# A change to a kernel

A Trainium2 kernel in raw Bass. Each change is traced through the code before it is run; then its result is given, and at the end why.

## The inputs

From the reference program:

~~~python
kernel_name = 'mk_dlrm_tower_d1_rec_r8_35d7d6'
~~~

The reference program's inputs, by name, type and shape:

~~~text
r_dense_t: float32 [512, 256]
ids: int32 [512, 26]
tbl_0: float32 [1000, 64]
tbl_1: float32 [1000, 64]
tbl_2: float32 [1000, 64]
tbl_3: float32 [1000, 64]
tbl_4: float32 [125000, 64]
tbl_5: float32 [1250, 64]
tbl_6: float32 [12500, 64]
tbl_7: float32 [12500, 64]
tbl_8: float32 [1250, 64]
tbl_9: float32 [1250, 64]
tbl_10: float32 [1000, 64]
tbl_11: float32 [125000, 64]
tbl_12: float32 [12500, 64]
tbl_13: float32 [1000, 64]
tbl_14: float32 [1250, 64]
tbl_15: float32 [1250, 64]
tbl_16: float32 [1250, 64]
tbl_17: float32 [125000, 64]
tbl_18: float32 [12500, 64]
tbl_19: float32 [1000, 64]
tbl_20: float32 [1250, 64]
tbl_21: float32 [1250, 64]
tbl_22: float32 [12500, 64]
tbl_23: float32 [1000, 64]
tbl_24: float32 [12500, 64]
tbl_25: float32 [12500, 64]
W_top1: float32 [768, 512]
b_top1: float32 [512]
W_top2: float32 [512, 256]
b_top2: float32 [256]
W_top3: float32 [256, 1]
L0_rec_Wd: float32 [128, 256]
L0_rec_gd: float32 [128]
L0_rec_bd: float32 [128]
L0_rec_Ws: float32 [128, 64]
L0_rec_gs: float32 [128]
L0_rec_bs: float32 [128]
L0_rec_Wsi: float32 [32, 26]
L0_rec_gsi: float32 [32]
L0_rec_bsi: float32 [32]
L0_rec_Wl: float32 [512, 528]
L0_rec_gl: float32 [512]
L0_rec_bl: float32 [512]
~~~

## The kernel

This version passes the check below. Parts that the changes do not touch are left out, as marked.

~~~python
from contextlib import ExitStack
import concourse.bass as bass
import numpy as np
from concourse import mybir
P = 128
BATCH, N_SPARSE, D_SPARSE, D_DENSE = 512, 26, 64, 256
E, PROJ, MAXD, DIMS_IN_USE = 128, 32, 512, 384
H1, H2 = 512, 256
EPS = 1e-5
QUARTERS = 4
QB = BATCH // QUARTERS
UNITS = 8
UB = QB // UNITS
TILES = QB * N_SPARSE // P
PERIOD = TILES // 2
BLOCK = 4
GROUPS = QB // BLOCK
BT = BLOCK * PROJ
BW = BT + BLOCK + 1
HALVES = 2
HB = UB // BLOCK // HALVES
KD = D_DENSE // P
KZ = DIMS_IN_USE // P
KTOP = KZ + KD
K1, K2 = H1 // P, H2 // P
XROWS = 2 * PROJ + 2
QT = P // PROJ
COLUMN_TILES = PROJ // QT
PAIR_TILES = COLUMN_TILES // 2
RELAY = 2
# ... lines 31 to 33 left out
def segments():
    out, col = [], 0
    for u in range(UNITS // 2):
        segs = []
        lo, hi = UB * u, UB * (u + 1)
        for t in range(PERIOD):
            first = max(lo, t * P // N_SPARSE)
# ... lines 41 to 46 left out
CHUNKS = chunk_pairs()
MIX, MIX_COLS = segments()
def pair_rows():
    out = []
    for kt in range(PAIR_TILES):
        for k in range(P):
            p, q = k % PROJ, QT * kt + k // PROJ
            upper = not q < p <= q + PROJ // 2
            out.append((p, q + PROJ // 2 * upper, upper))
    return out
def tower(nc, tables, ids, bases, eye, ws, wsi, owner, gs, bs, dense, wd, gd, bd, wl, wlx, upper, gpq, bpq, fold, foldx, xscale,
# ... lines 58 to 61 left out
    with ctx:
# ... lines 63 to 66 left out
        def sem(name):
            return ctx.enter_context(nc.semaphore(name))
        ids_sb = sb("ids_sb", [P, QUARTERS * TILES], i32)
        bases_sb = sb("bases_sb", [P, QUARTERS * TILES], i32)
        rows_sb = sb("rows_sb", [P, QUARTERS * TILES], i32)
        eye_sb = sb("eye_sb", [P, P])
# ... lines 73 to 93 left out
        tx = sb("tx", [E, 2, UB // BLOCK, BW])
        crossed = sb("crossed", [P, BW, GROUPS])
        pairsT = sb("pairsT", [P, COLUMN_TILES, QB])
        extraT = sb("extraT", [P, QB])
# ... lines 98 to 101 left out
        xstat = sb("xstat", [P, QUARTERS, 6])
        xmv = sb("xmv", [P, QUARTERS, 2])
        xstd = sb("xstd", [P, QUARTERS])
        xrstd = sb("xrstd", [P, QUARTERS])
        xn = sb("xn", [P, QUARTERS, E])
        xT = sb("xT", [E, QUARTERS, BLOCK, GROUPS])
# ... lines 108 to 111 left out
        wl_sb = sb("wl_sb", [P, PAIR_TILES, MAXD])
        wlx_sb = sb("wlx_sb", [PROJ, MAXD])
        wx = sb("wx", [XROWS, MAXD])
        upper_sb = sb("upper_sb", [P, PAIR_TILES], i32)
        gpq_sb = sb("gpq_sb", [P, 2, PAIR_TILES])
        bpq_sb = sb("bpq_sb", [P, 2, PAIR_TILES])
        gg = sb("gg", [P, PAIR_TILES])
        fold_sb = sb("fold_sb", [P, PAIR_TILES, XROWS])
        foldx_sb = sb("foldx_sb", [PROJ, XROWS])
        xscale_sb = sb("xscale_sb", [XROWS, 1])
        w1_sb = sb("w1_sb", [P, KTOP, H1])
        b1_sb = sb("b1_sb", [P, K1])
        w2_sb = sb("w2_sb", [P, K1, H2])
        b2_sb = sb("b2_sb", [P, K2])
        w3_sb = sb("w3_sb", [P, K2])
        gl_sb = sb("gl_sb", [P, KZ])
        bl_sb = sb("bl_sb", [P, KZ])
        wstat = sb("wstat", [P, 6])
        wmv = sb("wmv", [P, 2])
        wstd = sb("wstd", [P, 1])
        wrstd = sb("wrstd", [P, 1])
        zn = sb("zn", [P, DIMS_IN_USE])
        hz = sb("hz", [P, KZ, QB])
        h1 = sb("h1", [P, K1, QB])
        h2 = sb("h2", [P, K2, QB])
        y_all = sb("y_all", [1, QUARTERS, QB])
        pT = bank("pT")
        pY = [bank("pY0"), bank("pY1")]
        pA = [bank("pA0"), bank("pA1")]
        pZ = [bank("pZ0"), bank("pZ1")]
        pW = bank("pW")
# ... lines 143 to 148 left out
        wl_in = sem("wl_in")
# ... lines 150 to 169 left out
        wx_made = sem("wx_made")
        wl_ready = sem("wl_ready")
        gathered = [sem(f"gathered{u}") for u in range(UNITS)]
# ... lines 173 to 178 left out
        yn_ready = sem("yn_ready")
        mixed = sem("mixed")
        y2_ready = sem("y2_ready")
        squared2 = sem("squared2")
        summed2 = sem("summed2")
        std2_ready = sem("std2_ready")
        rstd2_ready = sem("rstd2_ready")
        x_placed = sem("x_placed")
        t_ready = sem("t_ready")
# ... lines 188 to 193 stand in the diff
        link_stats = sem("link_stats")
        link_mean = sem("link_mean")
        link_std = sem("link_std")
        link_rstd = sem("link_rstd")
        z_ready = sem("z_ready")
        z_transposed = sem("z_transposed")
        hz_ready = sem("hz_ready")
        top1_done = sem("top1_done")
# ... lines 202 to 207 stand in the diff
        def after(eng, semaphore, value):
            if not (isinstance(value, int) and value <= 0):
                eng.wait_ge(semaphore, value)
        def run_rounds(eng, step):
            for i in (0, 1):
                for s in range(UNITS):
                    step(i, s)
            with eng.Fori(2, QUARTERS) as i:
                for s in range(UNITS):
                    step(i, s)
            for s in range(LAG_Z):
                step(QUARTERS, s)
        def unit(i, s, lag):
            q, u = (i, s - lag) if s >= lag else (i - 1, s - lag + UNITS)
            if isinstance(i, int) and (q < 0 or q >= QUARTERS):
                return None
            return q, u
# ... lines 225 to 246 stand in the diff
            groups = slice(width * part, width * (part + 1))
            for b4 in samples:
                rows, at = slice(PROJ * b4, PROJ * (b4 + 1)), GROUPS * b4 + width * part
                for j in range(QT):
                    copy(pairsT[PROJ * j:PROJ * (j + 1), :, at:at + width],
                         crossed[rows, PROJ * b4 + j:PROJ * (b4 + 1):QT, groups])
                copy(extraT[0:PROJ, at:at + width], crossed[rows, BT + b4, groups])
                last = copy(extraT[PROJ:2 * PROJ, at:at + width], crossed[rows, BW - 1, groups])
            return last
        @block.gpsimd
        def _(pool):
            pool.wait_ge(rows_ready, 1)
            for q in range(QUARTERS):
                for u in range(UNITS):
                    lo, hi = 2 * CHUNKS[u][0], 2 * CHUNKS[u][1]
                    after(pool, transposed, UNITS * (q - 1) + u + 1)
                    for t in range(lo, hi):
                        c = q * TILES + t
                        nc.gpsimd.indirect_dma_start(
                            emb[:, t, :], None, tables[:, :],
                            bass.IndirectOffsetOnAxis(rows_sb[:, c:c + 1], 0)).then_inc(gathered[u], 16)
        @block.sync
        def _(sp):
            sp.dma_start(ids_sb[:, :], ids).then_inc(ids_in, 16)
            sp.dma_start(bases_sb[:, :], bases).then_inc(ids_in, 16)
            sp.dma_start(dense_sb[:, :, :], dense).then_inc(dense_in, 16)
            sp.dma_start(wd_sb[:, :, :], wd).then_inc(dense_in, 16)
            sp.dma_start(ws_sb[:, :, :], ws).then_inc(ws_in, 16)
            sp.dma_start(eye_sb[:, :], eye).then_inc(ws_in, 16)
            sp.dma_start(wsi_sb[:, :, :], wsi).then_inc(wsi_in, 16)
            sp.dma_start(owner_sb[:, :], owner).then_inc(wsi_in, 16)
            sp.dma_start(gs_sb[:, :], gs).then_inc(gsbs_in, 16)
# ... lines 279 to 297 stand in the diff
            sp.dma_start(bl_sb[:, :], bl).then_inc(top_in, 16)
            for k in range(KTOP):
                sp.dma_start(w1_sb[:, k, :], w1[:, k, :]).then_inc(top_in, 16)
                if k == 2:
                    sp.wait_ge(gathered[4], 16 * 4)
            sp.wait_ge(gathered[5], 16 * 2)
            sp.dma_start(w2_sb[:, :, :], w2).then_inc(top_in, 16)
            sp.dma_start(b2_sb[:, :], b2).then_inc(top_in, 16)
            sp.dma_start(w3_sb[:, :], w3).then_inc(top_in, 16)
            sp.wait_ge(pW_free, QUARTERS + 1)
            sp.dma_start(out, y_all[:, :, :]).then_inc(y_out, 16)
            sp.wait_ge(y_out, 16)
        @block.tensor
        def _(pe):
            def keep_warm(products):
                for _ in range(products):
                    nc.tensor.matmul(pT[:, :], zeros[:, 0:P], zeros[:, :], start=True, stop=True)
            def project_x():
                pe.wait_ge(dense_in, 32)
                for t in range(QUARTERS):
                    for k in range(KD):
                        mm = nc.tensor.matmul(pW[:, E * t:E * (t + 1)], dense_sb[:, k, P * t:P * (t + 1)],
                                              wd_sb[:, k, :], start=k == 0, stop=k == KD - 1)
                mm.then_inc(x_projected, 1)
            def prepare_shift():
                pe.wait_ge(wsi_steps, 3)
                pe.wait_ge(gsbs_in, 32)
                nc.tensor.matmul(pZ[0][:, 0:PROJ], bs_rep[:, :], wsi_sb[0:N_SPARSE, 0, :],
                                 start=True, stop=True).then_inc(shift_made, 1)
            def transpose_x():
                pe.wait_ge(x_normed, 1)
                for t in range(QUARTERS):
                    mm = nc.tensor.transpose(pZ[1][:, P * t:P * (t + 1)], xn[:, t, :], eye_sb[:, :])
                mm.then_inc(x_transposed, 1)
            def sum_x():
                pe.wait_ge(shift_ready, 1)
# ... lines 334 to 345 stand in the diff
                pe.wait_ge(gathered[u], 32 * (hi - lo) * (q + 1))
                after(pe, embT_ready, n)
                for j in range(lo, hi):
                    mm = nc.tensor.transpose(pT[:, P * (j - lo):P * (j - lo + 1)],
                                             emb[:, 2 * j:2 * j + 2, :].rearrange("p t d -> p (t d)"), eye_sb[:, :])
                mm.then_inc(transposed, 1)
            def stage_y(q, u):
                n = UNITS * q + u
                lo, hi = CHUNKS[u]
                pe.wait_ge(embT_ready, n + 1)
                after(pe, yn_ready, n - 1)
                for j in range(hi - lo):
                    mm = nc.tensor.matmul(pY[u % 2][:, 2 * E * j:2 * E * (j + 1)], embT[:, u % 2, P * j:P * (j + 1)],
                                          ws_sb[:, :, :].rearrange("p t e -> p (t e)"), start=True, stop=True)
                mm.then_inc(projected, 1)
            def stage_a(q, u):
                n = UNITS * q + u
                pe.wait_ge(yn_ready, n + 1)
                if isinstance(q, int) and q == 0 and u < len(MIX):
                    pe.wait_ge(mix_ready, u + 1)
                after(pe, y2_ready, n - 1)
                segs = MIX[u % len(MIX)]
                for t, first, count, col in segs:
                    tile = PERIOD * (u // len(MIX)) + t
                    mm = nc.tensor.matmul(
                        pA[u % 2][:, PROJ * first:PROJ * (first + count)], yn[:, tile, :],
                        mix_sb[:, col // PROJ:col // PROJ + count, :].rearrange("p b c -> p (b c)"),
                        start=t == segs[0][0], stop=t == segs[-1][0], skip_group_check=True)
                mm.then_inc(mixed, 1)
            def stage_z(q, u):
                n = UNITS * q + u
                pe.wait_ge(t_ready, n + 1)
                pe.wait_ge(x_placed, n + 1)
                if isinstance(q, int) and n == 0:
                    pe.wait_ge(sx_ready, 1)
                for h in range(HALVES):
                    after(pe, cross_copied, HALVES * (n - 1) + h + 1)
                    for j in range(HB):
                        block_tx = tx[:, u % 2, HB * h + j]
                        mm = nc.tensor.matmul(pZ[h][:, BW * j:BW * (j + 1)], block_tx[:, 0:BT],
# ... lines 386 to 407 stand in the diff
                pe.wait_ge(top_in, TOP_LOADS)
                for c in range(lo, hi):
                    for k in range(KTOP):
                        rhs = hz[:, k, :] if k < KZ else dense_sb[:, k - KZ, bass.ts(q, QB)]
                        mm = nc.tensor.matmul(pW[:, QB * c:QB * (c + 1)], w1_sb[:, k, P * c:P * (c + 1)], rhs,
                                              start=k == 0, stop=k == KTOP - 1)
                if hi == K1:
                    mm.then_inc(top1_done, 1)
            def top2(q):
                pe.wait_ge(h1_ready, q + 1)
                for c in range(K2):
                    for k in range(K1):
                        mm = nc.tensor.matmul(pW[:, QB * c:QB * (c + 1)], w2_sb[:, k, P * c:P * (c + 1)], h1[:, k, :],
                                              start=k == 0, stop=k == K1 - 1)
                mm.then_inc(top2_done, 1)
            def top3(q):
                pe.wait_ge(h2_ready, q + 1)
                for k in range(K2):
                    mm = nc.tensor.matmul(pW[0:1, 0:QB], w3_sb[:, k:k + 1], h2[:, k, :],
                                          start=k == 0, stop=k == K2 - 1)
                mm.then_inc(top3_done, 1)
            def step(i, s):
                first = isinstance(i, int) and i == 0
                if (at := unit(i, s, LAG_Z)):
                    stage_z(*at)
                if not first and (at := unit(i, s, 0)):
# ... lines 434 to 436 left out
                if (at := quarter(i, s, TRANSPOSE)):
                    transpose_z(*at)
                for when, lo, hi in LINKS:
                    if (at := quarter(i, s, when)):
                        link(*at, lo, hi)
                for when, lo, hi in TOP1:
                    if (at := quarter(i, s, when)):
                        top1(*at, lo, hi)
                if (at := quarter(i, s, TOP2)):
                    top2(*at)
                if (at := quarter(i, s, TOP3)):
                    top3(*at)
                if first and s == 0:
                    prepare_shift()
                if first and s == 2:
                    transpose_x()
                if first and s == 3:
# ... lines 454 to 488 stand in the diff
            pe.wait_ge(zeros_ready, 1)
            keep_warm(WARM_START)
            project_x()
            pe.wait_ge(ws_in, 32)
            pe.wait_ge(ws_steps, 3)
            run_rounds(pe, step)
            finish()
        @block.scalar
        def _(act):
            def root_x():
                act.wait_ge(x_stats, 2 * QUARTERS)
                act.activation(xstd[:, :], xmv[:, :, 1], ACT.Sqrt, bias=eps[:, :]).then_inc(x_std, 1)
            def make_sx():
                act.wait_ge(sx_made, 1)
                act.activation(sx[:, :], pZ[0][0:1, :], ACT.Copy).then_inc(sx_ready, 1)
            def scale_wl(k):
                act.wait_ge(gg_ready, 1)
                act.wait_ge(wx_made, 1)
                act.activation(wl_sb[:, k, :], wl_sb[:, k, :], ACT.Copy, scale=gg[:, k:k + 1]).then_inc(wl_ready, 1)
            def copy_embT(q, u):
                n = UNITS * q + u
                w = P * (CHUNKS[u][1] - CHUNKS[u][0])
                act.wait_ge(transposed, n + 1)
                after(act, projected, n - 1)
                act.activation(embT[:, u % 2, 0:w], pT[:, 0:w], ACT.Copy).then_inc(embT_ready, 1)
            def square1(q, u):
                n = UNITS * q + u
                w = 2 * (CHUNKS[u][1] - CHUNKS[u][0])
                act.wait_ge(projected, n + 1)
                after(act, std1_ready, n - 1)
# ... lines 519 to 521 left out
            def root1(q, u):
                n = UNITS * q + u
                w = 2 * (CHUNKS[u][1] - CHUNKS[u][0])
                act.wait_ge(summed1, n + 1)
                after(act, rstd1_ready, n - 1)
                act.activation(std1[:, u % 2, 0:w], ss1[:, u % 2, 0:w], ACT.Sqrt, bias=eps[:, :],
                               scale=1.0 / E).then_inc(std1_ready, 1)
            def square2(q, u):
                n = UNITS * q + u
                act.wait_ge(y2_ready, n + 1)
                after(act, summed2, n - 1)
                act.activation(sq2[:, u % 2], y2[:, u % 2], ACT.Square).then_inc(squared2, 1)
            def root2(q, u):
                n = UNITS * q + u
                act.wait_ge(summed2, n + 1)
                after(act, rstd2_ready, n - 1)
                act.activation(std2[:, u % 2], ss2[:, u % 2], ACT.Sqrt, bias=eps[:, :],
                               scale=1.0 / PROJ).then_inc(std2_ready, 1)
            def copy_cross(q, u):
                n = UNITS * q + u
                for h in range(HALVES):
# ... lines 543 to 548 stand in the diff
                                   ACT.Copy).then_inc(cross_copied, 1)
            def root_link(q):
                act.wait_ge(link_mean, q + 1)
                act.activation(wstd[:, :], wmv[:, 1:2], ACT.Sqrt, bias=eps[:, :]).then_inc(link_std, 1)
            def copy_hz(q):
                act.wait_ge(z_transposed, q + 1)
                act.wait_ge(top_in, TOP_LOADS)
                for k in range(KZ):
                    a = act.activation(hz[:, k, :], pW[:, QB * k:QB * (k + 1)], ACT.Identity, bias=bl_sb[:, k:k + 1],
                                       scale=gl_sb[:, k:k + 1])
                a.then_inc(hz_ready, 1)
            def relu1(q):
                act.wait_ge(top1_done, q + 1)
                for c in range(K1):
                    a = act.activation(h1[:, c, :], pW[:, QB * c:QB * (c + 1)], ACT.Relu, bias=b1_sb[:, c:c + 1])
                a.then_inc(h1_ready, 1)
            def relu2(q):
                act.wait_ge(top2_done, q + 1)
                for c in range(K2):
                    a = act.activation(h2[:, c, :], pW[:, QB * c:QB * (c + 1)], ACT.Relu, bias=b2_sb[:, c:c + 1])
                a.then_inc(h2_ready, 1)
            def step(i, s):
                first = isinstance(i, int) and i == 0
                if (at := unit(i, s, LAG_Y)):
                    copy_embT(*at)
                if first and s == 1:
                    root_x()
                if (at := unit(i, s, LAG_Y2)):
                    square2(*at)
                if (at := unit(i, s, LAG_Z)):
                    copy_cross(*at)
                if (at := unit(i, s, LAG_Y)):
                    square1(*at)
                    root1(*at)
                if first and s == 4:
# ... lines 584 to 589 stand in the diff
                    copy_hz(*at)
                if (at := quarter(i, s, TOP1[-1][0])):
                    relu1(*at)
                if (at := quarter(i, s, TOP2)):
# ... lines 594 to 610 stand in the diff
            act.wait_ge(consts_ready, 1)
            act.activation(std2[:, 0, 0:1], eps[:, :], ACT.Sqrt)
            run_rounds(act, step)
            finish()
        @block.vector
        def _(dve):
            V = nc.vector
            def prepare():
                V.memset(zeros[:, :], 0.0).then_inc(zeros_ready, 1)
                V.memset(ones[:, :], 1.0)
                V.memset(tx[:, :, :, BW - 1:BW], 1.0)
                V.memset(extraT[2 * PROJ:3 * PROJ, :], 1.0).then_inc(relaid, 1)
                V.memset(eps[:, :], EPS).then_inc(consts_ready, 1)
                dve.wait_ge(ids_in, 32)
                V.tensor_tensor(rows_sb[:, :], ids_sb[:, :], bases_sb[:, :], ALU.add).then_inc(rows_ready, 1)
                dve.wait_ge(ws_in, 32)
                V.tensor_reduce(ws_mean[:, :], ws_sb[:, :, :], AX.X, ALU.add).then_inc(ws_steps, 1)
                dve.wait_ge(ws_steps, 1)
                V.tensor_scalar(ws_mean[:, :], ws_mean[:, :], 1.0 / E, None, ALU.mult).then_inc(ws_steps, 1)
                dve.wait_ge(ws_steps, 2)
                V.tensor_tensor(ws_sb[:, :, :], ws_sb[:, :, :], ws_mean[:, :, None].broadcast_to([P, 2, E]),
                                ALU.subtract).then_inc(ws_steps, 1)
            def centre_wsi():
                dve.wait_ge(wsi_in, 32)
                V.tensor_reduce(wsi_mean[:, :], wsi_sb[:, :, :], AX.X, ALU.add).then_inc(wsi_steps, 1)
                dve.wait_ge(wsi_steps, 1)
                V.tensor_scalar(wsi_mean[:, :], wsi_mean[:, :], 1.0 / PROJ, None, ALU.mult).then_inc(wsi_steps, 1)
                dve.wait_ge(wsi_steps, 2)
                V.tensor_tensor(wsi_sb[:, :, :], wsi_sb[:, :, :],
                                wsi_mean[:, :, None].broadcast_to([P, PERIOD, PROJ]), ALU.subtract).then_inc(wsi_steps, 1)
            def spread_mix(u):
                dve.wait_ge(wsi_steps, 3)
                for t, first, count, col in MIX[u]:
                    blocks = slice(col // PROJ, col // PROJ + count)
                    v = V.tensor_tensor(mix_sb[:, blocks, :], wsi_sb[:, t:t + 1, :].broadcast_to([P, count, PROJ]),
                                        owner_sb[:, blocks, None].broadcast_to([P, count, PROJ]), ALU.mult)
                v.then_inc(mix_ready, 1)
            def stats_x():
                dve.wait_ge(x_projected, 1)
                for t in range(QUARTERS):
                    V.bn_stats(xstat[:, t, :], pW[:, E * t:E * (t + 1)]).then_inc(x_stats, 1)
                dve.wait_ge(x_stats, QUARTERS)
                for t in range(QUARTERS):
                    V.bn_aggr(xmv[:, t, :], xstat[:, t, :]).then_inc(x_stats, 1)
            def norm_x():
                dve.wait_ge(x_std, 1)
                V.reciprocal(xrstd[:, :], xstd[:, :]).then_inc(x_rstd, 1)
                dve.wait_ge(x_rstd, 1)
                for t in range(QUARTERS):
                    v = V.tensor_scalar(xn[:, t, :], pW[:, E * t:E * (t + 1)], xmv[:, t, 0:1], xrstd[:, t:t + 1],
                                        ALU.subtract, ALU.mult)
                v.then_inc(x_normed, 1)
            def affine_x():
                dve.wait_ge(gdbd_in, 32)
                dve.wait_ge(x_transposed, 1)
                V.tensor_scalar(xT[:, :, :, :].rearrange("e q b g -> e (q b g)"), pZ[1][:, :], gd_sb[:, :],
                                bd_sb[:, :], ALU.mult, ALU.add).then_inc(x_ready, 1)
            def make_shift():
                dve.wait_ge(shift_made, 1)
                dve.wait_ge(gsbs_in, 32)
                V.tensor_copy(shift[:, :], pZ[0][:, 0:PROJ]).then_inc(shift_ready, 1)
            def fold_link():
                dve.wait_ge(wl_in, 16 * (PAIR_TILES + 7))
                V.tensor_tensor(gg[:, :], gpq_sb[:, 0, :], gpq_sb[:, 1, :], ALU.mult).then_inc(gg_ready, 1)
                V.scalar_tensor_tensor(fold_sb[:, :, XROWS - 1], bpq_sb[:, 0, :], float(E), bpq_sb[:, 1, :],
                                       ALU.mult, ALU.mult).then_inc(fold_ready, 1)
            def scale_link():
                dve.wait_ge(wx_made, 1)
                V.tensor_scalar(wx[:, :], pW[0:XROWS, :], xscale_sb[:, :], None, ALU.mult).then_inc(pW_free, 1)
            def invert1(q, u):
                n = UNITS * q + u
                w = 2 * (CHUNKS[u][1] - CHUNKS[u][0])
                dve.wait_ge(std1_ready, n + 1)
                after(dve, yn_ready, n - 1)
                V.reciprocal(rstd1[:, u % 2, 0:w], std1[:, u % 2, 0:w]).then_inc(rstd1_ready, 1)
            def norm1(q, u):
                n = UNITS * q + u
                lo, hi = 2 * CHUNKS[u][0], 2 * CHUNKS[u][1]
                w = hi - lo
                dve.wait_ge(rstd1_ready, n + 1)
                after(dve, mixed, n - UNITS + 2)
                V.tensor_tensor(yn[:, lo:hi, :], pY[u % 2][:, 0:w * E].rearrange("p (t e) -> p t e", e=E),
                                rstd1[:, u % 2, 0:w, None].broadcast_to([P, w, E]), ALU.mult).then_inc(yn_ready, 1)
            def affine2(q, u):
                n = UNITS * q + u
                dve.wait_ge(mixed, n + 1)
                after(dve, squared2, n - 1)
                after(dve, t_ready, n - 1)
                V.scalar_tensor_tensor(y2[:, u % 2], pA[u % 2][:, :].rearrange("e (b c) -> e b c", c=PROJ),
                                       gs_sb[:, :], shift[:, None, :].broadcast_to([E, UB, PROJ]),
                                       ALU.mult, ALU.add).then_inc(y2_ready, 1)
            def sum2(q, u):
                n = UNITS * q + u
                dve.wait_ge(squared2, n + 1)
                after(dve, std2_ready, n - 1)
                V.tensor_reduce(ss2[:, u % 2], sq2[:, u % 2], AX.X, ALU.add).then_inc(summed2, 1)
            def invert2(q, u):
                n = UNITS * q + u
                dve.wait_ge(std2_ready, n + 1)
                after(dve, t_ready, n - 1)
                V.reciprocal(rstd2[:, u % 2], std2[:, u % 2]).then_inc(rstd2_ready, 1)
            def place_x(q, u):
                n = UNITS * q + u
                after(dve, cross_done, HALVES * (n - 1))
                g = (UB // BLOCK) * u
                V.tensor_copy(tx[:, u % 2, :, BT:BT + BLOCK],
                              xT[:, q, :, g:g + UB // BLOCK].rearrange("e b g -> e g b")
                              if isinstance(q, int) else
                              xT[:, bass.ds(q, 1), :, g:g + UB // BLOCK].rearrange("e o b g -> e (o g) b")
                              ).then_inc(x_placed, 1)
            def norm2(q, u):
                n = UNITS * q + u
                dve.wait_ge(rstd2_ready, n + 1)
                V.tensor_tensor(tx[:, u % 2, :, 0:BT].rearrange("e g (b c) -> e g b c", b=BLOCK),
                                y2[:, u % 2].rearrange("e (g b) c -> e g b c", b=BLOCK),
                                rstd2[:, u % 2].rearrange("e (g b) -> e g b", b=BLOCK)[:, :, :, None]
                                .broadcast_to([E, UB // BLOCK, BLOCK, PROJ]), ALU.mult).then_inc(t_ready, 1)
# ... lines 728 to 737 stand in the diff
                V.copy_predicated(pairsT[:, 0:PAIR_TILES, :],
                                  upper_sb[:, :, None].broadcast_to([P, PAIR_TILES, QB]),
# ... lines 740 to 753 stand in the diff
                y_q = y_all[:, q, :] if isinstance(q, int) else y_all[:, bass.ds(q, 1), :].rearrange("o q b -> o (q b)")
                V.tensor_scalar(y_q, pW[0:1, 0:QB], 1.0, None, ALU.mult).then_inc(pW_free, 1)
            def step(i, s):
                first = isinstance(i, int) and i == 0
                if first and s == 0:
                    stats_x()
# ... lines 760 to 769 stand in the diff
                    affine2(*at)
# ... lines 771 to 776 stand in the diff
                    norm2(*at)
                if (at := unit(i, s, LAG_Y2)):
                    sum2(*at)
                if first and s < len(MIX) - 1:
                    spread_mix(s + 1)
                for when, part, samples in RELAYS:
                    if (at := quarter(i, s, when)):
                        relay_on_dve(*at, part, samples)
                if (at := quarter(i, s, OVERLAY)):
                    overlay(*at)
                if (at := quarter(i, s, LINKED)):
                    link_norm(*at)
                if (at := quarter(i, s, TOP3)):
                    copy_y(*at)
            prepare()
# ... lines 792 to 801 stand in the diff
    from concourse.bass_utils import run_bass_kernel_spmd
    a = {name: np.asarray(value) for name, value in inputs.items()}
    tables = [a[f"tbl_{n}"] for n in range(N_SPARSE)]
    f32 = a["W_top1"].dtype
    starts = np.cumsum([0] + [t.shape[0] for t in tables[:-1]]).astype(np.int32)
    bases = np.tile(starts, BATCH).reshape(QUARTERS * TILES, P).T
    ids = a["ids"].reshape(QUARTERS * TILES, P).T
    ws = np.zeros((P, 2, E), f32)
# ... lines 810 to 812 left out
    for u, segs in enumerate(MIX):
        for t, first, count, col in segs:
            for b in range(count):
                sample = (t * P + np.arange(P)) // N_SPARSE
                owner[:, col // PROJ + b] = sample == UB * u + first + b
    dense = a["r_dense_t"].reshape(QUARTERS, GROUPS, BLOCK, KD, P).transpose(4, 3, 0, 2, 1).reshape(P, KD, BATCH)
    wd = a["L0_rec_Wd"].T.reshape(KD, P, E).transpose(1, 0, 2)
    wl = np.zeros((PAIR_TILES * P, MAXD), f32)
    gpq = np.zeros((2, PAIR_TILES * P), f32)
    bpq = np.zeros((2, PAIR_TILES * P), f32)
    fold = np.zeros((PAIR_TILES * P, XROWS), f32)
    g, b = a["L0_rec_gsi"], a["L0_rec_bsi"]
    for r, (p, q, upper) in enumerate(pair_rows()):
        if not (upper and p == q - PROJ // 2):
            hi, lo = max(p, q), min(p, q)
            wl[r] = a["L0_rec_Wl"][:, (hi + 1) * hi // 2 + lo + 1]
            gpq[:, r] = g[p], g[q]
            bpq[:, r] = b[p], b[q]
            fold[r, PROJ + p], fold[r, PROJ + q] = b[q], b[p]
    upper = np.array([u for _, _, u in pair_rows()], np.int32).reshape(PAIR_TILES, P).T
    wlx = a["L0_rec_Wl"][:, [(p + 1) * p // 2 for p in range(PROJ)]].T
    foldx = np.zeros((PROJ, XROWS), f32)
# ... lines 835 to 839 left out
    arrays = {
        "tables": np.concatenate(tables), "ids": ids, "bases": bases, "eye": np.eye(P, dtype=f32), "ws": ws,
        "wsi": wsi, "owner": owner, "gs": a["L0_rec_gs"][:, None], "bs": a["L0_rec_bs"][None, :], "dense": dense, "wd": wd,
        "gd": a["L0_rec_gd"][:, None], "bd": a["L0_rec_bd"][:, None], "wl": k_tiles(wl), "wlx": wlx, "upper": upper,
        "gpq": gpq.reshape(2, PAIR_TILES, P).transpose(2, 0, 1), "bpq": bpq.reshape(2, PAIR_TILES, P).transpose(2, 0, 1),
        "fold": k_tiles(fold), "foldx": foldx, "xscale": xscale,
        "w1": k_tiles(np.concatenate([a["W_top1"][:DIMS_IN_USE], a["W_top1"][MAXD:]])),
        "b1": k_tiles(a["b_top1"]), "w2": k_tiles(a["W_top2"]), "b2": k_tiles(a["b_top2"]),
        "w3": k_tiles(a["W_top3"])[:, :, 0],
        "gl": k_tiles(a["L0_rec_gl"][:DIMS_IN_USE]), "bl": k_tiles(a["L0_rec_bl"][:DIMS_IN_USE]),
# ... lines 850 to 853 left out
    out = nc.dram_tensor("out_y", (1, QUARTERS, QB), mybir.dt.float32, kind="ExternalOutput").ap()
# ... lines 855 to 857 left out
    return y.reshape(QUARTERS, BLOCK, GROUPS).transpose(0, 2, 1).reshape(BATCH, 1)
~~~

## The check

Each version is built for the chip and then run in the instruction-level simulator with its race detector on. The run must end, and the outputs must be finite and agree with the reference within bounds. A version can fail by a data race, a semaphore race, a deadlock, NaN or inf, wrong values, a read of memory that it has not written, or a refusal by the build. The simulator fills memory that was never written with NaN and refuses most reads of bytes that still belong to an earlier tile.

## Change 1, to the kernel above

~~~diff
--- before.py
+++ after.py
@@ -188,6 +188,7 @@
         cross_done = sem("cross_done")
         cross_copied = sem("cross_copied")
         relaid = sem("relaid")
+        relaid_act = sem("relaid_act")
         extra_ready = sem("extra_ready")
         overlaid = sem("overlaid")
         linked = sem("linked")
@@ -202,6 +203,9 @@
         h1_ready = sem("h1_ready")
         top2_done = sem("top2_done")
         h2_ready = sem("h2_ready")
+        hz_by_dve = sem("hz_by_dve")
+        h1_by_dve = sem("h1_by_dve")
+        h2_by_dve = sem("h2_by_dve")
         top3_done = sem("top3_done")
         pW_free = sem("pW_free")
         y_out = sem("y_out")
@@ -225,22 +229,31 @@
         def quarter(i, s, when):
             if s != when[1] or isinstance(i, int) and not 0 <= i - when[0] < QUARTERS:
                 return None
+            if isinstance(i, int) and i == QUARTERS and when > TRANSPOSE:
+                return None
             return (i - when[0],)
         TOP_LOADS = 16 * (KTOP + 6)
         LAG_Y, LAG_YN, LAG_A, LAG_Y2, LAG_T, LAG_Z = 1, 2, 2, 3, 4, 5
         RELAYS = [((1, 1), 0, (0,)), ((1, 2), 0, (1,)), ((1, 3), 0, (2,)), ((1, 4), 0, (3,)),
-                  ((1, 5), 1, (0, 1)), ((1, 6), 1, (2, 3))]
+                  ((1, 5), 1, (0, 1)), ((1, 6), 1, (2,))]
+        ACT_RELAY = (1, 6), 1, (3,)
         OVERLAY = (1, 6)
         LINKS = [((1, 7), 0, PAIR_TILES // 2), ((2, 0), PAIR_TILES // 2, PAIR_TILES)]
         LINKED = LINKS[-1][0]
         TRANSPOSE = (2, 1)
-        TOP1 = [((2, 2), 0, K1 // 2), ((2, 3), K1 // 2, K1)]
-        TOP2 = (2, 4)
-        TOP3 = (2, 5)
-        WARM_START, WARM_RELAY, WARM_NORM = 5, 3, 1
+        TOP1 = [((2, 2), 0, 1), ((2, 3), 1, 3), ((2, 4), 3, K1)]
+        TOP2 = (2, 5)
+        TOP3 = (2, 6)
+        WARM_START = 4
         LAST = QUARTERS - 1
-        ACT_SAMPLES = (3,)
         TOP1_BANKS, TOP2_BANKS = [*pY, *pA], pZ
+        HZ_ON_ACT = 1
+        def is_last(q):
+            return isinstance(q, int) and q == LAST
+        def link_bank(q):
+            return pT if is_last(q) else pW
+        def hz_bank(q, k):
+            return pW if not is_last(q) else pZ[0] if k < HZ_ON_ACT else pT
         block = ctx.enter_context(nc.Block())
         def relay(copy, part, samples):
             width = GROUPS // RELAY
@@ -279,19 +292,19 @@
             sp.dma_start(bs_rep[:, :], bs.broadcast_to([N_SPARSE, E])).then_inc(gsbs_in, 16)
             sp.dma_start(gd_sb[:, :], gd).then_inc(gdbd_in, 16)
             sp.dma_start(bd_sb[:, :], bd).then_inc(gdbd_in, 16)
-            sp.wait_ge(gathered[0], 16 * 4)
-            sp.dma_start(wl_sb[:, 0, :], wl[:, 0, :]).then_inc(wl_in, 16)
-            sp.dma_start(wl_sb[:, 1, :], wl[:, 1, :]).then_inc(wl_in, 16)
-            sp.dma_start(fold_sb[:, :, :], fold).then_inc(wl_in, 16)
-            sp.wait_ge(gathered[1], 16 * 4)
-            sp.dma_start(wl_sb[:, 2, :], wl[:, 2, :]).then_inc(wl_in, 16)
-            sp.dma_start(wl_sb[:, 3, :], wl[:, 3, :]).then_inc(wl_in, 16)
-            sp.dma_start(wlx_sb[:, :], wlx).then_inc(wl_in, 16)
-            sp.dma_start(upper_sb[:, :], upper).then_inc(wl_in, 16)
             sp.dma_start(gpq_sb[:, :, :], gpq).then_inc(wl_in, 16)
             sp.dma_start(bpq_sb[:, :, :], bpq).then_inc(wl_in, 16)
             sp.dma_start(foldx_sb[:, :], foldx).then_inc(wl_in, 16)
             sp.dma_start(xscale_sb[:, :], xscale).then_inc(wl_in, 16)
+            sp.wait_ge(gathered[0], 16 * 4)
+            sp.dma_start(fold_sb[:, :, :], fold).then_inc(wl_in, 16)
+            sp.dma_start(wl_sb[:, 0, :], wl[:, 0, :]).then_inc(wl_in, 16)
+            sp.dma_start(wl_sb[:, 1, :], wl[:, 1, :]).then_inc(wl_in, 16)
+            sp.dma_start(wl_sb[:, 2, :], wl[:, 2, :]).then_inc(wl_in, 16)
+            sp.wait_ge(gathered[1], 16 * 4)
+            sp.dma_start(wl_sb[:, 3, :], wl[:, 3, :]).then_inc(wl_in, 16)
+            sp.dma_start(wlx_sb[:, :], wlx).then_inc(wl_in, 16)
+            sp.dma_start(upper_sb[:, :], upper).then_inc(wl_in, 16)
             sp.wait_ge(gathered[3], 16 * 4)
             sp.dma_start(b1_sb[:, :], b1).then_inc(top_in, 16)
             sp.dma_start(gl_sb[:, :], gl).then_inc(top_in, 16)
@@ -334,12 +347,13 @@
                 pe.wait_ge(x_ready, 1)
                 nc.tensor.matmul(pZ[0][0:1, :], ones[:, :], xT[:, :, :, :].rearrange("e q b g -> e (q b g)"),
                                  start=True, stop=True).then_inc(sx_made, 1)
-            def prepare_link():
+            def prepare_link(lo, hi):
                 pe.wait_ge(fold_ready, 1)
-                for k in range(PAIR_TILES):
+                for k in range(lo, hi):
                     nc.tensor.matmul(pW[0:XROWS, :], fold_sb[:, k, :], wl_sb[:, k, :], start=k == 0, stop=False)
-                nc.tensor.matmul(pW[0:XROWS, :], foldx_sb[:, :], wlx_sb[:, :],
-                                 start=False, stop=True).then_inc(wx_made, 1)
+                if hi == PAIR_TILES:
+                    nc.tensor.matmul(pW[0:XROWS, :], foldx_sb[:, :], wlx_sb[:, :],
+                                     start=False, stop=True).then_inc(wx_made, 1)
             def stage_t(q, u):
                 n = UNITS * q + u
                 lo, hi = CHUNKS[u]
@@ -386,22 +400,24 @@
                                               block_tx, start=True, stop=True)
                     mm.then_inc(cross_done, 1)
             def link(q, lo, hi):
+                pL = link_bank(q)
                 if lo == 0:
-                    pe.wait_ge(pW_free, q + 1)
+                    if not is_last(q):
+                        pe.wait_ge(pW_free, q + 1)
                     pe.wait_ge(extra_ready, q + 1)
-                    nc.tensor.matmul(pW[:, :], extraT[0:XROWS, :], wx[:, :], start=True, stop=False)
+                    nc.tensor.matmul(pL[:, :], extraT[0:XROWS, :], wx[:, :], start=True, stop=False)
                     if isinstance(q, int) and q == 0:
                         pe.wait_ge(wl_ready, PAIR_TILES)
                     pe.wait_ge(overlaid, q + 1)
                 for k in range(lo, hi):
-                    mm = nc.tensor.matmul(pW[:, :], pairsT[:, k, :], wl_sb[:, k, :], start=False,
+                    mm = nc.tensor.matmul(pL[:, :], pairsT[:, k, :], wl_sb[:, k, :], start=False,
                                           stop=k == PAIR_TILES - 1)
                 if hi == PAIR_TILES:
                     mm.then_inc(linked, 1)
             def transpose_z(q):
                 pe.wait_ge(z_ready, q + 1)
                 for k in range(KZ):
-                    mm = nc.tensor.transpose(pW[:, P * k:P * (k + 1)], zn[:, P * k:P * (k + 1)], eye_sb[:, :])
+                    mm = nc.tensor.transpose(hz_bank(q, k)[:, P * k:P * (k + 1)], zn[:, P * k:P * (k + 1)], eye_sb[:, :])
                 mm.then_inc(z_transposed, 1)
             def top1(q, lo, hi):
                 pe.wait_ge(hz_ready, q + 1)
@@ -454,35 +470,48 @@
                     sum_x()
                 if (at := unit(i, s, LAG_A)):
                     stage_a(*at)
+                if first and s == 3:
+                    prepare_link(0, PAIR_TILES // 2)
                 if first and s == 4:
-                    prepare_link()
+                    prepare_link(PAIR_TILES // 2, PAIR_TILES)
                 if first:
                     stage_t(i, s)
             def finish():
-                top3(LAST - 1)
-                keep_warm(WARM_RELAY)
+                top1(LAST - 1, 0, K1)
                 link(LAST, 0, PAIR_TILES)
                 for c in range(K1):
                     for k in range(KZ, KTOP):
                         nc.tensor.matmul(TOP1_BANKS[c][:, 0:QB], w1_sb[:, k, P * c:P * (c + 1)],
                                          dense_sb[:, k - KZ, QB * LAST:QB * (LAST + 1)], start=k == KZ, stop=False)
-                keep_warm(WARM_NORM)
                 transpose_z(LAST)
-                pe.wait_ge(hz_ready, LAST + 1)
-                for c in range(K1):
-                    for k in range(KZ):
+                top2(LAST - 1)
+                for k in range(KZ):
+                    if k < HZ_ON_ACT:
+                        pe.wait_ge(hz_ready, LAST + k + 1)
+                    else:
+                        pe.wait_ge(hz_by_dve, k - HZ_ON_ACT + 1)
+                    for c in range(K1):
                         mm = nc.tensor.matmul(TOP1_BANKS[c][:, 0:QB], w1_sb[:, k, P * c:P * (c + 1)], hz[:, k, :],
                                               start=False, stop=k == KZ - 1)
-                    mm.then_inc(top1_done, 1)
+                        if k == KZ - 1:
+                            mm.then_inc(top1_done, 1)
+                top3(LAST - 1)
                 for k in range(K1):
-                    pe.wait_ge(h1_ready, LAST + k + 1)
+                    if k % 2 == 0:
+                        pe.wait_ge(h1_ready, LAST + k // 2 + 1)
+                    else:
+                        pe.wait_ge(h1_by_dve, k // 2 + 1)
                     for c in range(K2):
                         mm = nc.tensor.matmul(TOP2_BANKS[c][:, 0:QB], w2_sb[:, k, P * c:P * (c + 1)], h1[:, k, :],
                                               start=k == 0, stop=k == K1 - 1)
                         if k == K1 - 1:
                             mm.then_inc(top2_done, 1)
+                pe.wait_ge(pW_free, LAST + 1)
                 for k in range(K2):
-                    pe.wait_ge(h2_ready, LAST + k + 1)
+                    if k % 2 == 0:
+                        pe.wait_ge(h2_ready, LAST + k // 2 + 1)
+                    else:
+                        pe.wait_ge(h2_by_dve, k // 2 + 1)
                     mm = nc.tensor.matmul(pW[0:1, 0:QB], w3_sb[:, k:k + 1], h2[:, k, :],
                                           start=k == 0, stop=k == K2 - 1)
                 mm.then_inc(top3_done, 1)
@@ -543,6 +572,8 @@
                     act.wait_ge(cross_done, HALVES * n + h + 1)
                     if u % (UNITS // RELAY) == 0 and h == 0:
                         after(act, relaid, RELAY * (q - 1) + u // (UNITS // RELAY) + 2)
+                        if u > 0:
+                            after(act, relaid_act, q)
                     g = (UB // BLOCK) * u + HB * h
                     act.activation(crossed[:, :, g:g + HB].rearrange("p c g -> p g c"),
                                    pZ[h][:, 0:HB * BW].rearrange("p (g c) -> p g c", c=BW),
@@ -584,6 +615,8 @@
                     make_sx()
                 if isinstance(i, int) and i == 1 and s < PAIR_TILES:
                     scale_wl(s)
+                if (at := quarter(i, s, ACT_RELAY[0])):
+                    relay_on_act(*at, *ACT_RELAY[1:])
                 if (at := quarter(i, s, LINKED)):
                     root_link(*at)
                 if (at := quarter(i, s, TRANSPOSE)):
@@ -594,17 +627,23 @@
                     relu2(*at)
                 if (at := unit(i, s, LAG_Y2)):
                     root2(*at)
+            def relay_on_act(q, part, samples):
+                act.wait_ge(cross_copied, HALVES * (UNITS * q + UNITS // RELAY * (part + 1)))
+                relay(lambda to, of: act.activation(to, of, ACT.Copy), part, samples).then_inc(relaid_act, 1)
             def finish():
-                act.wait_ge(linked, LAST)
-                act.wait_ge(cross_copied, HALVES * UNITS * QUARTERS)
-                relay(lambda out, in_: act.activation(out, in_, ACT.Copy), RELAY - 1, ACT_SAMPLES).then_inc(relaid, 1)
+                relay_on_act(LAST, *ACT_RELAY[1:])
+                relu1(LAST - 1)
                 root_link(LAST)
-                copy_hz(LAST)
-                for c in range(K1):
+                act.wait_ge(z_transposed, LAST + 1)
+                for k in range(HZ_ON_ACT):
+                    act.activation(hz[:, k, :], hz_bank(LAST, k)[:, QB * k:QB * (k + 1)], ACT.Identity, bias=bl_sb[:, k:k + 1],
+                                   scale=gl_sb[:, k:k + 1]).then_inc(hz_ready, 1)
+                relu2(LAST - 1)
+                for c in range(0, K1, 2):
                     act.wait_ge(top1_done, LAST + c + 1)
                     act.activation(h1[:, c, :], TOP1_BANKS[c][:, 0:QB], ACT.Relu,
                                    bias=b1_sb[:, c:c + 1]).then_inc(h1_ready, 1)
-                for c in range(K2):
+                for c in range(0, K2, 2):
                     act.wait_ge(top2_done, LAST + c + 1)
                     act.activation(h2[:, c, :], TOP2_BANKS[c][:, 0:QB], ACT.Relu,
                                    bias=b2_sb[:, c:c + 1]).then_inc(h2_ready, 1)
@@ -728,10 +767,11 @@
             def relay_on_dve(q, part, samples):
                 dve.wait_ge(cross_copied, HALVES * (UNITS * q + UNITS // RELAY * (part + 1)))
                 v = relay(V.tensor_copy, part, samples)
-                if samples[-1] == BLOCK - 1 or q is LAST and samples[-1] == ACT_SAMPLES[0] - 1 and part == RELAY - 1:
+                if samples[-1] == (BLOCK if part == 0 else ACT_RELAY[2][0]) - 1:
                     v.then_inc(relaid, 1)
             def overlay(q):
-                dve.wait_ge(relaid, RELAY * (q + 1) + 1 + (q is LAST))
+                dve.wait_ge(relaid_act, q + 1)
+                dve.wait_ge(relaid, RELAY * (q + 1) + 1)
                 V.tensor_copy(extraT[2 * PROJ:2 * PROJ + 1, :],
                               sx[0:1, QB * q:QB * (q + 1)] if isinstance(q, int) else
                               sx[0:1, bass.ts(q, QB)]).then_inc(extra_ready, 1)
@@ -740,14 +780,14 @@
                                   pairsT[:, PAIR_TILES:COLUMN_TILES, :]).then_inc(overlaid, 1)
             def link_norm(q):
                 dve.wait_ge(linked, q + 1)
-                V.bn_stats(wstat[:, :], pW[:, :]).then_inc(link_stats, 1)
+                V.bn_stats(wstat[:, :], link_bank(q)[:, :]).then_inc(link_stats, 1)
                 dve.wait_ge(consts_ready, 1)
                 dve.wait_ge(link_stats, q + 1)
                 V.bn_aggr(wmv[:, :], wstat[:, :]).then_inc(link_mean, 1)
                 dve.wait_ge(link_std, q + 1)
                 V.reciprocal(wrstd[:, :], wstd[:, :]).then_inc(link_rstd, 1)
                 dve.wait_ge(link_rstd, q + 1)
-                V.tensor_scalar(zn[:, :], pW[:, 0:DIMS_IN_USE], wmv[:, 0:1], wrstd[:, :],
+                V.tensor_scalar(zn[:, :], link_bank(q)[:, 0:DIMS_IN_USE], wmv[:, 0:1], wrstd[:, :],
                                 ALU.subtract, ALU.mult).then_inc(z_ready, 1)
             def copy_y(q):
                 dve.wait_ge(top3_done, q + 1)
@@ -760,10 +800,6 @@
                     make_shift()
                 if first and s == 1:
                     norm_x()
-                if first and s == 2:
-                    affine_x()
-                if first and s == 4:
-                    fold_link()
                 if first and s == 5:
                     scale_link()
                 if (at := unit(i, s, LAG_Y2)):
@@ -771,6 +807,9 @@
                 if (at := unit(i, s, LAG_YN)):
                     invert1(*at)
                     norm1(*at)
+                if first and s == 2:
+                    affine_x()
+                    fold_link()
                 if (at := unit(i, s, LAG_T)):
                     invert2(*at)
                     place_x(*at)
@@ -792,10 +831,23 @@
             centre_wsi()
             spread_mix(0)
             run_rounds(dve, step)
-            relay_on_dve(LAST, RELAY - 1, tuple(range(ACT_SAMPLES[0])))
-            copy_y(LAST - 1)
+            for _, part, samples in RELAYS[-2:]:
+                relay_on_dve(LAST, part, samples)
             overlay(LAST)
             link_norm(LAST)
+            dve.wait_ge(z_transposed, LAST + 1)
+            for k in range(HZ_ON_ACT, KZ):
+                V.tensor_scalar(hz[:, k, :], hz_bank(LAST, k)[:, QB * k:QB * (k + 1)], gl_sb[:, k:k + 1], bl_sb[:, k:k + 1],
+                                ALU.mult, ALU.add).then_inc(hz_by_dve, 1)
+            for c in range(1, K1, 2):
+                dve.wait_ge(top1_done, LAST + c + 1)
+                V.tensor_scalar(h1[:, c, :], TOP1_BANKS[c][:, 0:QB], b1_sb[:, c:c + 1], 0.0,
+                                ALU.add, ALU.max).then_inc(h1_by_dve, 1)
+            copy_y(LAST - 1)
+            for c in range(1, K2, 2):
+                dve.wait_ge(top2_done, LAST + c + 1)
+                V.tensor_scalar(h2[:, c, :], TOP2_BANKS[c][:, 0:QB], b2_sb[:, c:c + 1], 0.0,
+                                ALU.add, ALU.max).then_inc(h2_by_dve, 1)
             copy_y(LAST)
 def kernel(**inputs):
     import concourse.bacc as bacc
~~~

### Trace

1. Hunks in order.
- New semaphores `relaid_act`, `hz_by_dve`, `h1_by_dve`, `h2_by_dve`.
- `quarter` drops round `i == QUARTERS` slots later than `TRANSPOSE`. The relay of sample 3, part 1 moves to ACT. TOP1, TOP2 and TOP3 move to (2,2..4), (2,5), (2,6). `link_bank` gives pT and `hz_bank` gives pZ[0] or pT for q=3.
- SP: the `wl_in` loads are reordered.
- PE: `prepare_link` is split over s=3 and s=4. `link` and `transpose_z` use the new banks. `finish` is rewritten.
- ACT: `copy_cross` waits on `relaid_act`, `relay_on_act` is added, `finish` is rewritten.
- DVE: `relaid` condition, `overlay` waits, `link_norm` bank, `affine_x` and `fold_link` placement, new tail.

2. Constants: UB=16, GROUPS=32, PAIR_TILES=4, KZ=3, K1=4, K2=2, LAST=3, relay width 16. Rounds: i=0, 1, Fori 2..3, then i=4 with s=0..4. In round 4, slots (1,1)..(1,4) run for q=3, (2,0) and (2,1) run for q=2, and (2,2)..(2,4) are dropped. So top1(2), relu1(2), top2(2), relu2(2), top3(2) and copy_y(2) fall to the tails, and all six are printed there.

3. `wl_in`: 11 loads, 4+1+3+1+2, against `16 * (PAIR_TILES + 7)` = 176. Only the full count is waited on, so the reordering is harmless. `fold_link` at DVE (0,2) needs `gathered[1]` ≥ 64, which Pool reaches at q=0 because `after(pool, transposed, ...)` is ≤0 there.

4. `prepare_link(0,2)` at (0,3) writes pW after project_x results were read. `norm_x` reads pW at DVE (0,1), and `transpose_x` waited on `x_normed` at (0,2). The group stays open until (0,4). No other round-0 matmul targets pW, since all quarter slots begin at i≥1. `scale_wl` waits on `wx_made`. Closed.

5. `relaid` counts. The memset gives 1. Part 0 increments at samples (3,), since BLOCK−1=3. Part 1 increments at (2,), since 3−1=2. That is two per quarter. `overlay` waits for 2(q+1)+1, which is 3 at q=0 and 9 at q=3. In the tail, the part-0 relay at (4,4) gives 8 and `RELAYS[-2:]` gives 9. `relaid_act` reaches q+1 at (q+1,6), and 4 in `finish`. The counts match.

6. `relay_on_act(q)` reads `crossed` groups 16..31 after `cross_copied` ≥ 16q+16. `copy_cross(q+1, 4)` overwrites them after `relaid_act` ≥ q+1. Closed.

7. Writes of `relay_on_act(q)`. With b4=3 and part=1, `at` = 112, so it writes `pairsT[:, :, 112:128]`, `extraT[0:PROJ, 112:128]` and `extraT[PROJ:2*PROJ, 112:128]`. Earlier accesses to those bytes by other engines:
- overlay(q−1) on DVE: `copy_predicated` reads and writes pairsT.
- link(q−1) on PE: reads `extraT[0:XROWS, :]` and `pairsT[:, k, :]`, at (q,7) and (q+1,0).

The old `finish` had `act.wait_ge(linked, LAST)`, and it is removed. Does something else order these? ACT runs `root_link(q−1)` at (q+1,0), which waits on `link_mean` ≥ q. That follows `link_norm`'s wait on `linked` ≥ q. link(q−1) itself waited on `overlaid`. `relay_on_act(q)` comes later on ACT, at (q+1,6), or in `finish` after (4,0). The chain closes both accesses.

8. PE finish, `top1(2,0,4)` into pW. It waits on `hz_ready` ≥ 3, so copy_hz(2) has read pW. It reads hz, and then `top1_done` reaches 3.

9. `link(3)` into pT.
- Last pT reader: copy_embT(3,7) at ACT (4,0). stage_y(3,7) waits on `embT_ready` ≥ 32 earlier on PE. The call of stage_y is in lines left out.
- `extra_ready` ≥ 4 also follows `relaid_act` ≥ 4, issued on ACT after that copy.
- Skipping `pW_free` is sound, since `wx` was ordered at q=0.

10. Dense matmuls into pY and pA. The last readers are norm1 and affine2, which precede overlay(3) on DVE. The position after link(3) is unchanged.

11. `transpose_z(3)` waits on `z_ready` ≥ 4, so link_norm(3) has finished reading pT. k=0 writes pZ[0][:,0:128]. Its last reader is copy_cross(3,7), closed by `cross_copied` ≥ 64 through the relays and `extra_ready`. k=1 and k=2 write pT[:,128:384]. ACT then reads pZ[0] and DVE reads pT, which are different banks.

12. Writes of hz by ACT and DVE, against top1(2)'s reads of hz. Both wait on `z_transposed` ≥ 4. The Trainium skill, "PSUM — Partial Sum Buffer", states that matmuls start and complete in program order, and top1(2) precedes the transposes. Closed.

13. `top2(2)` waits on `h1_ready` ≥ 3, so relu1(2) has finished reading pW. On ACT the order is relay, relu1(2), root_link(3), hz, relu2(2). After the relay, each wait is met by PE work issued earlier, for root_link(3) through DVE's link_norm(3): top1(2), link(3), transpose_z(3), top2(2). There is no cycle.

14. Tail top1. `hz_ready` ≥ 4 covers k=0, and `hz_by_dve` 1 and 2 cover k=1 and k=2. `top1_done` goes 4..7 for c=0..3, matching waits of LAST+c+1. The h1 writes follow top2(2)'s reads through PE order. ACT reads pY0 and pA0, DVE reads pY1 and pA1. Can a reader of bank c collide with PE? PE writes c+1.. in other banks after the increment, so no.

15. `top3(2)` waits on `h2_ready` ≥ 3, so relu2(2) has read pW. `top3_done` becomes 3, and copy_y(2) reads pW[0:1]. `pW_free` counts: scale_link 1, copy_y(0) 2, copy_y(1) 3, copy_y(2) 4. The wait `LAST + 1` = 4 holds the last top3. copy_y(3) gives 5, which is SP's wait. In the rounds, copy_y(q) at (q+2,6) precedes link(q+1)'s wait of q+2 at (q+2,7), and link(2) needs 3 at (3,7).

16. Tail top2 into pZ[0] and pZ[1].
- ACT's hz read of pZ[0] is closed by `hz_ready` ≥ 4.
- h1 waits: k=0 needs `h1_ready` 4, k=2 needs 5, and k=1 and k=3 need `h1_by_dve` 1 and 2.
- `top2_done` goes 4, 5. ACT writes h2[0] after 4, and DVE writes h2[1] after 5.
- top3(2)'s reads of h2 come earlier on PE.
- DVE's write of h2[1] against relu2(2)'s write: ordered via `h2_ready` ≥ 3, top3(2), `top2_done`.
- DVE's writes of h1[1] and h1[3] against relu1(2): ordered via `h1_ready` ≥ 3.

17. In-round changes. top1 in three pieces opens groups on disjoint pW columns, each complete before the next `start`. relu1 waits on `top1_done` after hi=4. `relay_on_act` sits before relu1 and relu2 in its step and waits only on ACT's own copy at the previous s. overlay at the same (1,6) follows it. At that step DVE runs overlay before copy_y, and PE's top3 needs only relu2 from s=5.

18. `affine_x` now runs after norm1 at (0,2), reading pZ[1]. `unit(0,2,2)` is (0,0), and it needs `std1_ready` from ACT (0,1). PE's `transpose_x` at (0,2) needs only `x_normed`. stage_a(0,0) follows it and needs `yn_ready`, which norm1 gives first. PE at (0,3) waits on `fold_ready`, and DVE reaches it without later PE work.

19. Operands. The new `tensor_scalar` calls take one PSUM tensor input with fp32 pointer scalars, or one pointer and an immediate. add followed by max with 0.0 equals Relu with bias. The bias and scale tiles are ordered through PE's `top_in` waits. Each new semaphore has a single incrementing engine, and `relaid` now has DVE only.

20. No fault was found. The riskiest new access is `relay_on_act` overwriting pairsT and extraT without its former `linked` wait. `root_link`'s `act.wait_ge(link_mean, q + 1)` closes it. The version is expected to pass.

Verdict before the run: it passes the check (chance of passing: 77 in 100).

### Result

The version passed the check.

## Why change 1 passed

A near version failed with a data race:

~~~text
PsumBankConflict: PSUM bank conflict (core 0): Activation READ(pT) and the earlier DVE READ(pT) both use PSUM bank 0, partitions 0-31, and nothing orders them: the earlier instruction is DVE instruction #466 and engine Activation is only synchronized with DVE instructions through #464.
[cut]
~~~

From that version to this one:

~~~diff
--- before.py
+++ after.py
@@ -253,4 +253,6 @@
         def link_bank(q):
             return pT if is_last(q) else pW
+        def hz_bank(q, k):
+            return pW if not is_last(q) else pZ[0] if k < HZ_ON_ACT else pT
         block = ctx.enter_context(nc.Block())
         def relay(copy, part, samples):
@@ -416,5 +418,5 @@
                 pe.wait_ge(z_ready, q + 1)
                 for k in range(KZ):
-                    mm = nc.tensor.transpose(link_bank(q)[:, P * k:P * (k + 1)], zn[:, P * k:P * (k + 1)], eye_sb[:, :])
+                    mm = nc.tensor.transpose(hz_bank(q, k)[:, P * k:P * (k + 1)], zn[:, P * k:P * (k + 1)], eye_sb[:, :])
                 mm.then_inc(z_transposed, 1)
             def top1(q, lo, hi):
@@ -635,5 +637,5 @@
                 act.wait_ge(z_transposed, LAST + 1)
                 for k in range(HZ_ON_ACT):
-                    act.activation(hz[:, k, :], pT[:, QB * k:QB * (k + 1)], ACT.Identity, bias=bl_sb[:, k:k + 1],
+                    act.activation(hz[:, k, :], hz_bank(LAST, k)[:, QB * k:QB * (k + 1)], ACT.Identity, bias=bl_sb[:, k:k + 1],
                                    scale=gl_sb[:, k:k + 1]).then_inc(hz_ready, 1)
                 relu2(LAST - 1)
@@ -836,5 +838,5 @@
             dve.wait_ge(z_transposed, LAST + 1)
             for k in range(HZ_ON_ACT, KZ):
-                V.tensor_scalar(hz[:, k, :], pT[:, QB * k:QB * (k + 1)], gl_sb[:, k:k + 1], bl_sb[:, k:k + 1],
+                V.tensor_scalar(hz[:, k, :], hz_bank(LAST, k)[:, QB * k:QB * (k + 1)], gl_sb[:, k:k + 1], bl_sb[:, k:k + 1],
                                 ALU.mult, ALU.add).then_inc(hz_by_dve, 1)
             for c in range(1, K1, 2):
~~~

The place most likely to break is the new split of the last quarter's `hz` evacuation between two engines. ACT (k=0) and DVE (k=1, 2) both wait only on `z_transposed` ≥ `LAST + 1` = 4, and nothing orders them against each other.

The deciding rule comes from the Trainium skill, "PSUM — Partial Sum Buffer". Two engines must not access one bank × 32-partition quadrant at once, and this covers read against read and disjoint columns. The message applies the same rule.

In the near version all three transposes went to `link_bank(q)`, which is pT, and both engines read `pT[:, QB * k:QB * (k + 1)]`. The message reports "Activation READ(pT) and the earlier DVE READ(pT)" in bank 0. The pair is likely ACT's k=0 read and a DVE `hz` read (#466), with #464 likely the `z_ready` instruction of `link_norm`.

The line that keeps this version right is `return pW if not is_last(q) else pZ[0] if k < HZ_ON_ACT else pT`. ACT reads pZ[0] and DVE reads pT[:, 128:384].

Borrowing pZ[0] is ordered on both sides. Its last reader, `copy_cross`, precedes the transpose through `cross_copied` ≥ 64, `overlay`, `link` and `z_ready`. The tail top2 rewrites it only after PE's wait for `hz_ready` ≥ 4. The kernel was not run on the chip.

The trace in hindsight. Step 11 decided it: "ACT then reads pZ[0] and DVE reads pT, which are different banks", and step 16 closed the reuse of pZ[0]. Step 20 ranked `relay_on_act` riskiest, while the near run points to the `hz` banks.

Step 17 is false in "ACT's own copy at the previous s". With `LAG_Z` = 5, `copy_cross(q, 7)` runs at (q+1,4), two slots before the relay at (q+1,6). The wait is still met.

Step 9 leaned on the left-out call of `stage_y`, but also closed through the printed `extra_ready` chain. Step 10 did not cover the read in `square1`, whose instruction is left out. The pass settles both for the simulator only.

To carry over. When a change splits the evacuation of a PSUM result between ACT and DVE behind one shared wait, check that the two engines read different banks or quadrants, since disjoint columns and read-only access do not avoid a conflict. Then check the previous reader and the next writer of any bank borrowed for the split.
